# A change to a kernel

A Trainium2 kernel in Tile for eight cores. Each change is traced through the code before it is run; then its result is given, and at the end why.

## The inputs

From the reference program:

~~~python
kernel_name = 'mk_early_fusion_d1_tok_img1024_r4_d3165b'
~~~

The reference program's inputs, by name, type and shape, before any split over the cores:

~~~text
x: bfloat16 [8, 512, 256, 4]
txt: bfloat16 [8, 128, 256]
L0_tok_weight: bfloat16 [256, 4]
L0_tok_weighted_sum: bfloat16 [256, 256]
L0_attn_W_Q: bfloat16 [16, 64, 256]
L0_attn_b_Q: bfloat16 [16, 64]
L0_attn_W_K: bfloat16 [16, 64, 256]
L0_attn_b_K: bfloat16 [16, 64]
L0_attn_W_V: bfloat16 [16, 64, 256]
L0_attn_b_V: bfloat16 [16, 64]
L0_attn_W_O: bfloat16 [16, 256, 64]
L0_attn_b_O: bfloat16 [256]
L0_ffn_w_gate: bfloat16 [768, 256]
L0_ffn_w_up: bfloat16 [768, 256]
L0_ffn_w_down: bfloat16 [256, 768]
~~~

## The kernel

This version passes the check below.

~~~python
import concourse.bass as bass
import concourse.tile as tile
from concourse import mybir
from concourse.masks import make_identity
FP = mybir.dt.float32
BF = mybir.dt.bfloat16
I16 = mybir.dt.int16
U16 = mybir.dt.uint16
I8 = mybir.dt.int8
ALU = mybir.AluOpType
AF = mybir.ActivationFunctionType
AX = mybir.AxisListType
GROUPS = [list(range(8))]
T = 640
NT = 5
NH = 16
def input_shard_spec():
    m = ("core_a", "core_b", "hbm")
    return {"x": (m, None, None, None), "txt": (m, None, None)}
def kernel(tc, ins, outs):
    nc = tc.nc
    out = outs[0]
    from contextlib import ExitStack
    with ExitStack() as es:
        const = es.enter_context(tc.sbuf_pool(name="const", bufs=1))
        big = es.enter_context(tc.sbuf_pool(name="big", bufs=1))
        work = es.enter_context(tc.sbuf_pool(name="work", bufs=2))
        small = es.enter_context(tc.sbuf_pool(name="small", bufs=2))
        ps = es.enter_context(tc.psum_pool(name="ps", bufs=1))
        def psb(dt, name, shape):
            return ps.tile(shape, dt, name=name, tag="sc", bufs=2)
        def pss(dt, name, shape):
            return ps.tile(shape, dt, name=name, tag="acc", bufs=4)
        es.enter_context(tc.manual_schedule(engines={mybir.EngineType.PE, mybir.EngineType.Activation, mybir.EngineType.DVE, mybir.EngineType.Pool}))
        ws = const.tile([128, 2, 256], BF, name="ws")
        wt4 = const.tile([128, 2, 4], BF, name="wt4")
        xs = big.tile([128, 4, 1024], BF, name="xs", tag="t_xs")
        tx = const.tile([128, 256], BF, name="tx")
        wq = big.tile([128, 8, 256], BF, name="wq", tag="t_a")
        wk = big.tile([128, 8, 256], BF, name="wk", tag="t_b")
        wv = big.tile([128, 8, 256], BF, name="wv", tag="t_c")
        wo = big.tile([128, 2, 1024], BF, name="wo", tag="t_d")
        wg = big.tile([128, 6, 256], BF, name="wg")
        wu = big.tile([128, 6, 256], BF, name="wu")
        wd = big.tile([128, 2, 768], BF, name="wd")
        bqk = const.tile([16, 128], BF, name="bqk")
        bv = const.tile([128, 1024], BF, name="bv")
        bo = const.tile([128, 256], BF, name="bo")
        hkd = lambda a: a.rearrange("(j t) k d -> (t k) j d", t=2)
        xv = ins["x"].rearrange("b (p n) i d -> p (b n) (i d)", n=4)
        warm = const.tile([128, 512], BF, name="warm")
        nc.vector.memset(warm[:], 0.0)
        wp = ps.tile([128, 512], FP, name="warmp", tag="acc", bufs=4)
        for i in range(7):
            nc.tensor.matmul(wp[:], lhsT=warm[:, 0:128], rhs=warm[:], start=True, stop=True)
        wact = const.tile([1, 1], BF, name="wact")
        nc.scalar.activation(out=wact[:], in_=warm[0:1, 0:1], func=AF.Exp)
        nc.sync.dma_start(out=xs[:, 0, :], in_=xv[:, 0, :])
        nc.sync.dma_start(out=ws[:], in_=ins["L0_tok_weighted_sum"].rearrange("(c p) i -> p c i", p=128))
        nc.scalar.dma_start(out=wt4[:], in_=ins["L0_tok_weight"].rearrange("(c p) d -> p c d", p=128))
        nc.scalar.dma_start(out=tx[:], in_=ins["txt"].rearrange("b p d -> p (b d)"))
        for n in range(1, 4):
            nc.sync.dma_start(out=xs[:, n, :], in_=xv[:, n, :])
        nc.sync.dma_start(out=wq[:], in_=hkd(ins["L0_attn_W_Q"]))
        nc.sync.dma_start(out=wk[:], in_=hkd(ins["L0_attn_W_K"]))
        nc.gpsimd.dma_start(out=bqk[0:8, :], in_=ins["L0_attn_b_Q"].rearrange("(j t) k -> j (t k)", t=2))
        nc.gpsimd.dma_start(out=bqk[8:16, :], in_=ins["L0_attn_b_K"].rearrange("(j t) k -> j (t k)", t=2))
        nc.sync.dma_start(out=wv[:], in_=hkd(ins["L0_attn_W_V"]))
        nc.sync.dma_start(
            out=bv[:], in_=ins["L0_attn_b_V"].rearrange("h k -> (h k)").partition_broadcast(128))
        nc.sync.dma_start(out=wg[:], in_=ins["L0_ffn_w_gate"].rearrange("(c p) h -> p c h", p=128))
        nc.sync.dma_start(out=wu[:], in_=ins["L0_ffn_w_up"].rearrange("(c p) h -> p c h", p=128))
        wov = ins["L0_attn_W_O"].rearrange("h (c p) k -> p c h k", p=128)
        for c in range(2):
            nc.sync.dma_start(
                out=wo[:, c, :].rearrange("p (h k) -> p h k", h=16), in_=wov[:, c])
        nc.sync.dma_start(out=bo[:], in_=ins["L0_attn_b_O"][:].partition_broadcast(128))
        nc.sync.dma_start(out=wd[:], in_=ins["L0_ffn_w_down"].rearrange("(c p) i -> p c i", p=128))
        ident = const.tile([128, 128], BF, name="ident")
        make_identity(nc, ident[:])
        identf = const.tile([128, 128], FP, name="identf")
        nc.gpsimd.tensor_copy(out=identf[:], in_=ident[:])
        ones1 = const.tile([1, 128], FP, name="ones1")
        nc.gpsimd.memset(ones1[:], 1.0)
        mhalf = const.tile([128, 1], FP, name="mhalf")
        nc.gpsimd.memset(mhalf[:], -0.5)
        def copy(eng, out, in_):
            if eng == "act":
                nc.scalar.activation(out=out, in_=in_, func=AF.Copy)
            else:
                nc.vector.tensor_copy(out=out, in_=in_)
        def tr8(dst, srcs, eng, big_slot=True):
            n = len(srcs)
            p = psb(BF, "tr", [128, n * 128]) if big_slot else pss(BF, "tr", [128, n * 128])
            for i, b in enumerate(srcs):
                nc.tensor.transpose(p[:, i * 128:(i + 1) * 128], b, ident[:])
            copy(eng, dst, p[:])
        wc = big.tile([128, 2, 256, 4], BF, name="wc", tag="t_wc")
        wt4f = const.tile([128, 2, 4], FP, name="wt4f")
        nc.vector.tensor_copy(out=wt4f[:], in_=wt4[:])
        for c, d in ((0, 0), (0, 1), (0, 2), (0, 3), (1, 0)):
            nc.vector.tensor_scalar(out=wc[:, c, :, d], in0=ws[:, c, :], scalar1=wt4f[:, c, d:d + 1],
                                    scalar2=None, op0=ALU.mult)
        for c, d in ((1, 1), (1, 2), (1, 3)):
            nc.scalar.activation(out=wc[:, c, :, d], in_=ws[:, c, :], func=AF.Copy, scale=wt4f[:, c, d:d + 1])
        wcf = wc[:].rearrange("p c i d -> p c (i d)")
        wcT = big.tile([128, 8, 256], BF, name="wcT")
        h = big.tile([128, NT, 256], FP, name="h")
        xnT = big.tile([128, 2, T], BF, name="xnT", tag="t_xnT")
        lns = {}
        def ln_a(key, src):
            st = small.tile([128, 6], FP, name="st")
            nc.vector.bn_stats(out=st[:], in_=src)
            mv = small.tile([128, 2], FP, name="mv", bufs=3)
            nc.vector.bn_aggr(out=mv[:], in_=st[:])
            rs = small.tile([128, 1], FP, name="rs", bufs=3)
            ve = small.tile([128, 1], FP, name="ve")
            nc.vector.tensor_scalar(out=ve[:], in0=mv[:, 1:2], scalar1=1e-5, scalar2=None, op0=ALU.add)
            nc.gpsimd.tensor_tensor(out=rs[:], in0=ve[:], in1=mhalf[:], op=ALU.pow)
            lns[key] = (mv, rs, src)
        def ln_b(key):
            mv, rs, src = lns.pop(key)
            xn = work.tile([128, 256], BF, name="xn", tag="xn", bufs=3)
            nc.vector.tensor_scalar(out=xn[:], in0=src, scalar1=mv[:, 0:1], scalar2=rs[:],
                                    op0=ALU.subtract, op1=ALU.mult)
            xns[key] = xn
        def xn_transpose(n, xn, dstT, eng):
            p = pss(BF, "xntr", [128, 256])
            for c in range(2):
                nc.tensor.transpose(p[:, c * 128:(c + 1) * 128], xn[:, c * 128:(c + 1) * 128], ident[:])
            copy(eng, dstT[:, :, n * 128:(n + 1) * 128], p[:].rearrange("p (c t) -> p c t", c=2))
        xT = big.tile([128, 4, 8, 128], BF, name="xT", tag="t_xT")
        xns = {}
        def x_tr(n, eng):
            tr8(xT[:, n].rearrange("p k t -> p (k t)"), [xs[:, n, k * 128:(k + 1) * 128] for k in range(8)], eng)
        def tok(n):
            p = pss(FP, "hp", [128, 256])
            for k in range(8):
                nc.tensor.matmul(p[:], lhsT=xT[:, n, k, :], rhs=wcT[:, k, :], start=(k == 0), stop=(k == 7))
            ln_a(n, p[:])
            nc.scalar.activation(out=h[:, n, :], in_=p[:], func=AF.Copy)
        wqT = big.tile([128, 8, 2, 128], BF, name="wqT")
        wkT = big.tile([128, 8, 2, 128], BF, name="wkT")
        wvT = big.tile([128, 2, 1024], BF, name="wvT")
        bqkT = const.tile([128, 16], FP, name="bqkT")
        def w_tr(wT, w, hf, eng, big_slot=True):
            tr8(wT[:, 4 * hf:4 * hf + 4].rearrange("p j c m -> p (j c m)"),
                [w[:, j, c * 128:(c + 1) * 128] for j in range(4 * hf, 4 * hf + 4) for c in range(2)], eng, big_slot)
        def wc_tr(hf, eng):
            tr8(wcT[:, 4 * hf:4 * hf + 4].rearrange("p k o -> p (k o)"),
                [wcf[:, c, k * 128:(k + 1) * 128] for k in range(4 * hf, 4 * hf + 4) for c in range(2)], eng)
        nc.gpsimd.tensor_copy(out=h[:, 4, :], in_=tx[:])
        x_tr(0, "act")
        x_tr(1, "dve")
        wc_tr(0, "dve")
        wc_tr(1, "act")
        ln_a(4, h[:, 4, :])
        tok(0)
        ln_b(4)
        x_tr(2, "dve")
        tok(1)
        ln_b(0)
        x_tr(3, "act")
        xn_transpose(4, xns[4], xnT, "act")
        tok(2)
        ln_b(1)
        tok(3)
        xn_transpose(0, xns[0], xnT, "act")
        ln_b(2)
        w_tr(wqT, wq, 0, "act")
        xn_transpose(1, xns[1], xnT, "act")
        w_tr(wkT, wk, 0, "dve")
        ln_b(3)
        pb = pss(BF, "pb", [128, 16])
        nc.tensor.transpose(pb[:], bqk[:], ident[0:16, 0:16])
        nc.vector.tensor_copy(out=bqkT[:], in_=pb[:])
        xn_transpose(2, xns[2], xnT, "act")
        w_tr(wkT, wk, 1, "dve")
        xn_transpose(3, xns[3], xnT, "act")
        V = big.tile([128, NT, NH, 65], BF, name="V", tag="t_V")
        nc.gpsimd.memset(V[:, :, :, 64:65], 1.0)
        hs = (slice(0, 64), slice(64, 128))
        def v_tr(c):
            tr8(wvT[:, c, :], [wv[:, j, c * 128:(c + 1) * 128] for j in range(8)], "dve", big_slot=False)
        def vproj(half, s):
            p = pss(FP, "vp", [128, 512])
            for c in range(2):
                nc.tensor.matmul(p[:], lhsT=xnT[:, c, s * 128:(s + 1) * 128],
                                 rhs=wvT[:, c, half * 512:(half + 1) * 512], start=(c == 0), stop=(c == 1))
            nc.vector.tensor_tensor(
                out=V[:, s, half * 8:(half + 1) * 8, 0:64],
                in0=p[:].rearrange("p (h k) -> p h k", h=8),
                in1=bv[:, half * 512:(half + 1) * 512].rearrange("p (h k) -> p h k", h=8), op=ALU.add)
        QT, KT, pTs = {}, {}, {}
        def qk_chunks(j):
            QT[j] = work.tile([128, T], BF, name="QT")
            KT[j] = work.tile([128, T], BF, name="KT")
            res = []
            for i, (wT, t) in enumerate(((wkT, KT[j]), (wqT, QT[j]))):
                bcol = bqkT[:, (8 if i == 0 else 0) + j:(8 if i == 0 else 0) + j + 1]
                def f(wT=wT, t=t, bcol=bcol):
                    p = pss(FP, "qp", [128, 512])
                    for c in range(2):
                        nc.tensor.matmul(p[:], lhsT=wT[:, j, c, :], rhs=xnT[:, c, 0:512], start=(c == 0), stop=(c == 1))
                    nc.vector.tensor_scalar(out=t[:, 0:512], in0=p[:], scalar1=bcol, scalar2=None, op0=ALU.add)
                res.append((0.53, f))
            def rest():
                p = pss(FP, "qr", [128, 2, 128])
                for i, (wT, t) in enumerate(((wkT, KT[j]), (wqT, QT[j]))):
                    for c in range(2):
                        nc.tensor.matmul(p[:, i, :], lhsT=wT[:, j, c, :], rhs=xnT[:, c, 512:640], start=(c == 0), stop=(c == 1))
                for i, t in enumerate((KT[j], QT[j])):
                    nc.vector.tensor_scalar(out=t[:, 512:640], in0=p[:, i, :],
                                            scalar1=bqkT[:, (8 if i == 0 else 0) + j:(8 if i == 0 else 0) + j + 1],
                                            scalar2=None, op0=ALU.add)
            res.append((0.3, rest))
            return res
        def s_units(j):
            pT = pTs[j] = work.tile([128, NT, 2, T], BF, name="pT", tag="t_pT")
            res = []
            def main(s):
                p = psb(FP, "s", [128, 2, 512])
                for e in range(2):
                    nc.tensor.matmul(p[:, e, :], lhsT=KT[j][hs[e], s * 128:(s + 1) * 128], rhs=QT[j][hs[e], 0:512],
                                     start=True, stop=True)
                nc.scalar.activation(out=pT[:, s, :, 0:512], in_=p[:], func=AF.Exp, scale=0.125)
            def rem(a, b):
                p = psb(FP, "s", [128, 2, 512])
                for s in range(a, b):
                    for e in range(2):
                        nc.tensor.matmul(p[:, e, (s - a) * 128:(s - a + 1) * 128],
                                         lhsT=KT[j][hs[e], s * 128:(s + 1) * 128], rhs=QT[j][hs[e], 512:640],
                                         start=True, stop=True)
                nc.scalar.activation(
                    out=pT[:, a:b, :, 512:640].rearrange("p s e q -> p e s q"),
                    in_=p[:, :, 0:(b - a) * 128].rearrange("p e (s q) -> p e s q", s=b - a),
                    func=AF.Exp, scale=0.125)
            for s in range(NT):
                res.append(lambda s=s: main(s))
            res.append(lambda: rem(0, 4))
            res.append(lambda: rem(4, 5))
            return res
        rsum = const.tile([128, NH, NT], FP, name="rsum")
        ctxT = big.tile([128, 8, T], BF, name="ctxT", tag="t_ctxT")
        ctxs = {}
        def pv_chunks(j):
            ctxs[j] = work.tile([128, NT, 128], BF, name="ctx")
            res = []
            for e in range(2):
                hh = 2 * j + e
                box = {}
                for q in range(NT):
                    def f(q=q, e=e, hh=hh, box=box):
                        if q == 0:
                            box["p"] = pss(FP, "o", [128, NT, 65])
                        p = box["p"]
                        for s in range(NT):
                            nc.tensor.matmul(p[:, q, :], lhsT=pTs[j][:, s, e, q * 128:(q + 1) * 128], rhs=V[:, s, hh, :],
                                             start=(s == 0), stop=(s == NT - 1))
                        if q == NT - 1:
                            nc.vector.tensor_copy(out=rsum[:, hh, :].unsqueeze(2), in_=p[:, :, 64:65])
                            rc = small.tile([128, NT], FP, name="rc")
                            nc.vector.reciprocal(out=rc[:], in_=rsum[:, hh, :])
                            nc.vector.tensor_tensor(out=ctxs[j][:, :, e * 64:(e + 1) * 64], in0=p[:, :, 0:64],
                                                    in1=rc[:].unsqueeze(2).to_broadcast([128, NT, 64]), op=ALU.mult)
                    res.append((0.17, f))
            return res
        def ctx_tr(j):
            p = pss(BF, "ctr", [128, T])
            for n in range(NT):
                nc.tensor.transpose(p[:, n * 128:(n + 1) * 128], ctxs[j][:, n, :], ident[:])
            nc.vector.tensor_copy(out=ctxT[:, j, :], in_=p[:])
        wgT = big.tile([128, 2, 768], BF, name="wgT")
        wuT = big.tile([128, 2, 768], BF, name="wuT")
        wdT = big.tile([128, 6, 256], BF, name="wdT")
        woT = big.tile([128, 8, 256], BF, name="woT", tag="t_wc")
        dqs = {}
        def dq_views(w):
            return w[:].rearrange("p c i -> p (c i)").rearrange("p (n b) -> p n b", b=32)
        def dq_max(w, nm, part):
            f = dq_views(w)
            if part == 0:
                dqs[nm] = {"am": work.tile([128, 48], FP, name="am"), "rec": work.tile([128, 48], FP, name="rec")}
            am, rec = dqs[nm]["am"], dqs[nm]["rec"]
            b = slice(part * 16, part * 16 + 16)
            nc.vector.tensor_reduce(out=am[:, b], in_=f[:, b], axis=AX.X, op=ALU.max, apply_absolute_value=True)
            if part == 2:
                nc.vector.tensor_scalar(out=am[:], in0=am[:], scalar1=1.0 / 7.0, scalar2=1e-12, op0=ALU.mult, op1=ALU.max)
                nc.vector.reciprocal(out=rec[:], in_=am[:])
                y = dqs[nm]["y"] = work.tile([128, 48, 32], FP, name="y", bufs=1)
                nc.gpsimd.tensor_tensor(out=y[:], in0=f, in1=rec[:].unsqueeze(2).to_broadcast([128, 48, 32]), op=ALU.mult)
        def dq_round(w, nm, part):
            f = dq_views(w)
            if part == 0:
                dqs[nm]["z"] = work.tile([128, 48, 32], I8, name="z", bufs=1)
            y, z, am = dqs[nm]["y"], dqs[nm]["z"], dqs[nm]["am"]
            b = slice(part * 24, part * 24 + 24)
            nc.vector.tensor_scalar(out=z[:, b], in0=y[:, b], scalar1=-8.0, scalar2=7.0, op0=ALU.max, op1=ALU.min)
            if part == 1:
                nc.gpsimd.tensor_tensor(out=f, in0=z[:], in1=am[:].unsqueeze(2).to_broadcast([128, 48, 32]), op=ALU.mult)
        def gu_tr(w, wT, c, eng):
            tr8(wT[:, c, :], [w[:, j, c * 128:(c + 1) * 128] for j in range(6)], eng, big_slot=False)
        def d_tr(hf):
            tr8(wdT[:, 3 * hf:3 * hf + 3].rearrange("p c m -> p (c m)"),
                [wd[:, c, j * 128:(j + 1) * 128] for j in range(3 * hf, 3 * hf + 3) for c in range(2)], "dve", big_slot=False)
        def o_tr(hf):
            tr8(woT[:, 4 * hf:4 * hf + 4].rearrange("p c m -> p (c m)"),
                [wo[:, c, j * 128:(j + 1) * 128] for j in range(4 * hf, 4 * hf + 4) for c in range(2)], "dve", big_slot=False)
        for _, f in qk_chunks(0):
            f()
        hb = h
        hhi = big.tile([128, NT, 256], BF, name="hhi")
        hlo = big.tile([128, NT, 256], BF, name="hlo")
        def residual():
            nc.gpsimd.tensor_tensor(out=hb[:], in0=h[:], in1=bo[:].unsqueeze(1).to_broadcast([128, NT, 256]), op=ALU.add)
            nc.gpsimd.tensor_copy(out=hhi[:], in_=hb[:])
            nc.gpsimd.tensor_tensor(out=hlo[:], in0=hb[:], in1=hhi[:], op=ALU.subtract)
        for j in range(8):
            fill = []
            if j + 1 < 8:
                fill += qk_chunks(j + 1)
            if j == 0:
                fill += [(0.53, lambda: v_tr(0)), (0.53, lambda: v_tr(1))]
                fill += [(0.53, lambda s=s: vproj(0, s)) for s in range(NT)]
            if j == 1:
                fill += [(0.53, lambda: w_tr(wqT, wq, 1, "dve", False))]
            if j >= 1:
                pvc = pv_chunks(j - 1)
                if j >= 2:
                    pvc.insert(5, (0.33, lambda j=j: ctx_tr(j - 2)))
                fill += pvc
            if j in (1, 2):
                fill += [(0.53, lambda s=s: vproj(1, s)) for s in ((0, 1, 2) if j == 1 else (3, 4))]
            if j == 7:
                fill += [(0.53, lambda: o_tr(0)), (0.53, lambda: o_tr(1)), (0.33, lambda: ctx_tr(6))]
            side = []
            if 2 <= j <= 4:
                w, nm = ((wg, "g"), (wu, "u"), (wd, "d"))[j - 2]
                side += [lambda w=w, nm=nm, k=k: dq_max(w, nm, k) for k in range(3)]
            if 3 <= j <= 5:
                w, nm = ((wg, "g"), (wu, "u"), (wd, "d"))[j - 3]
                side = [lambda w=w, nm=nm, k=k: dq_round(w, nm, k) for k in range(2)] + side
            if j == 1:
                side += [residual]
            for i, f in enumerate(side):
                fill.insert(2 + (i * len(fill)) // len(side), (0.0, f))
            units = s_units(j)
            batches = [[u] for u in units]
            tot = sum(t for t, _ in fill)
            done = 0.0
            fi = 0
            for bi, b in enumerate(batches):
                for u in b:
                    u()
                goal = tot * (bi + 1) / 7
                while fi < len(fill) and (done < goal - 0.05 or bi == 6):
                    done += fill[fi][0]
                    fill[fi][1]()
                    fi += 1
        acc = []
        for g in range(2):
            p = psb(FP, "wop", [128, 2, 512])
            acc += [p[:, 0, 0:256], p[:, 1, 0:256]]
        acc.append(pss(FP, "wop4", [128, 256])[:])
        sigd = small.tile([1, 1], FP, name="sigd")
        nc.scalar.activation(out=sigd[:], in_=ones1[:, 0:1], func=AF.Sigmoid)
        def wo_part(n):
            nc.tensor.matmul(acc[n], lhsT=ident[:], rhs=hhi[:, n, :], start=True, stop=False)
            nc.tensor.matmul(acc[n], lhsT=ident[:], rhs=hlo[:, n, :], start=False, stop=False)
            for c in range(7):
                nc.tensor.matmul(acc[n], lhsT=ctxT[:, c, n * 128:(n + 1) * 128], rhs=woT[:, c, :], start=False, stop=False)
        wo_part(0)
        wo_part(1)
        for _, f in pv_chunks(7):
            f()
        for n in range(2, NT):
            wo_part(n)
        ctx_tr(7)
        h2 = big.tile([128, NT, 256], FP, name="h2")
        xn2T = big.tile([128, 2, T], BF, name="xn2T")
        pmx = small.tile([128, NT], FP, name="pmx")
        for n in range(NT):
            nc.tensor.matmul(acc[n], lhsT=ctxT[:, 7, n * 128:(n + 1) * 128], rhs=woT[:, 7, :], start=False, stop=True)
        nmr = {}
        def ln2_stats(n):
            st = small.tile([128, 6], FP, name="st")
            nc.vector.bn_stats(out=st[:], in_=acc[n])
            mv = small.tile([128, 2], FP, name="mv", bufs=3)
            nc.vector.bn_aggr(out=mv[:], in_=st[:])
            rs = small.tile([128, 1], FP, name="rs", bufs=3)
            ve = small.tile([128, 1], FP, name="ve")
            nc.vector.tensor_scalar(out=ve[:], in0=mv[:, 1:2], scalar1=1e-5, scalar2=None, op0=ALU.add)
            nc.gpsimd.tensor_tensor(out=rs[:], in0=ve[:], in1=mhalf[:], op=ALU.pow)
            nmr[n] = (mv, rs)
        def ln2_apply(n):
            mv, rs = nmr[n]
            nm = small.tile([128, 1], FP, name="nm", bufs=3)
            nc.vector.tensor_scalar(out=nm[:], in0=mv[:, 0:1], scalar1=rs[:], scalar2=-1.0, op0=ALU.mult, op1=ALU.mult)
            xn = xns[n] = work.tile([128, 256], BF, name="xn", tag="xn", bufs=3)
            nc.scalar.activation(out=xn[:], in_=acc[n], func=AF.Identity, scale=rs[:], bias=nm[:])
            nc.scalar.activation(out=h2[:, n, :], in_=acc[n], func=AF.Copy)
        def ln2_tail(n):
            xn_transpose(n, xns[n], xn2T, "act")
            nc.vector.tensor_reduce(out=pmx[:, n:n + 1], in_=xns[n][:], axis=AX.X, op=ALU.max, apply_absolute_value=True)
        gu = [lambda w=w, wT=wT, c=c: gu_tr(w, wT, c, "act") for w, wT in ((wg, wgT), (wu, wuT)) for c in range(2)]
        ln2_stats(0)
        for n in range(NT):
            if n + 1 < NT:
                ln2_stats(n + 1)
            ln2_apply(n)
            if n >= 1:
                ln2_tail(n - 1)
        ln2_tail(NT - 1)
        for g in gu:
            g()
        def global_scale(pm, name, fill=None):
            p1 = pss(FP, "gm1", [1, 128])
            nc.tensor.transpose(p1[:], pm, identf[:])
            mine = small.tile([1, 1], FP, name=name + "mine")
            nc.vector.tensor_reduce(out=mine[:], in_=p1[:], axis=AX.X, op=ALU.max)
            every = small.tile([1, 8], FP, name=name + "every")
            with tc.collective(replica_groups=GROUPS, shared_outs=[every[:]], sems=1) as cc:
                (recv,) = cc.sems
                inc = cc.remote_dma_broadcast_einops(every[:].unsqueeze(2), mine[:], remote_sem=recv, repeat="R p f -> S p R f")
                cc.wait_inc(recv, inc, acquire=[every[:]])
            if fill is not None:
                fill()
            p2 = pss(FP, "gm2", [128, 8])
            nc.tensor.matmul(p2[:], lhsT=ones1[:], rhs=every[:], start=True, stop=True)
            g = small.tile([128, 1], FP, name=name + "g")
            nc.vector.tensor_reduce(out=g[:], in_=p2[:], axis=AX.X, op=ALU.max)
            sc = small.tile([128, 1], FP, name=name + "sc")
            nc.vector.tensor_scalar(out=sc[:], in0=g[:], scalar1=1.0 / 32767.0, scalar2=1e-12, op0=ALU.mult, op1=ALU.max)
            inv = small.tile([128, 1], FP, name=name + "inv")
            nc.vector.reciprocal(out=inv[:], in_=sc[:])
            return sc, inv
        pmx1 = small.tile([128, 1], FP, name="pmx1")
        nc.vector.tensor_reduce(out=pmx1[:], in_=pmx[:], axis=AX.X, op=ALU.max)
        sx, ix = global_scale(pmx1[:], "x", fill=lambda: (d_tr(0), d_tr(1)))
        xi = big.tile([128, 2, T], I16, name="xi", tag="t_xnT")
        xq = big.tile([128, 2, T], BF, name="xq")
        for hf in range(2):
            sl = slice(hf * 320, (hf + 1) * 320)
            nc.vector.tensor_scalar(out=xi[:, :, sl], in0=xn2T[:, :, sl], scalar1=ix[:], scalar2=None, op0=ALU.mult)
            nc.vector.tensor_scalar(out=xq[:, :, sl], in0=xi[:, :, sl], scalar1=sx[:], scalar2=None, op0=ALU.mult)
        ga = big.tile([128, 6, T], BF, name="ga", tag="t_xs")
        up = big.tile([128, 6, T], BF, name="up", tag="t_xT")
        class AbsMax:
            def __init__(self, name):
                self.name, self.n = name, 0
                self.acc = small.tile([128, 6], FP, name=name + "acc")
            def add(self, t):
                nc.vector.tensor_reduce(out=self.acc[:, self.n:self.n + 1], in_=t, axis=AX.X, op=ALU.max,
                                        apply_absolute_value=True)
                self.n += 1
            def result(self):
                r = small.tile([128, 1], FP, name=self.name + "r")
                nc.vector.tensor_reduce(out=r[:], in_=self.acc[:], axis=AX.X, op=ALU.max)
                return r
        def proj(m, wT, dst, am):
            p = psb(FP, "gu", [128, 2, 512])
            for hf in range(2):
                for c in range(2):
                    nc.tensor.matmul(p[:, hf, 0:320], lhsT=wT[:, c, m * 128:(m + 1) * 128],
                                     rhs=xq[:, c, hf * 320:(hf + 1) * 320], start=(c == 0), stop=(c == 1))
            nc.scalar.activation(out=dst[:, m, :].rearrange("p (a b) -> p a b", a=2), in_=p[:, :, 0:320], func=AF.Copy)
            am.add(dst[:, m, :])
        amg, ams = AbsMax("g"), AbsMax("s")
        for m in range(6):
            proj(m, wgT, ga, amg)
        rg = amg.result()
        amu = AbsMax("u")
        class Skip:
            def add(self, t):
                pass
        def ups():
            for m in range(6):
                proj(m, wuT, up, amu if m < 4 else Skip())
        sg, ig = global_scale(rg[:], "g", fill=ups)
        gi = work.tile([128, 6, T], I16, name="gi", tag="t_pT")
        ui = big.tile([128, 6, T], I16, name="ui")
        sig = work.tile([128, 6, T], BF, name="sig", tag="t_pT")
        sq = big.tile([128, 6, T], U16, name="sq", tag="t_ctxT")
        gs = big.tile([128, 6, T], BF, name="gs", tag="t_V")
        def st2_a(m):
            nc.vector.tensor_scalar(out=gi[:, m], in0=ga[:, m], scalar1=ig[:], scalar2=None, op0=ALU.mult)
            nc.scalar.activation(out=sig[:, m], in_=gi[:, m], func=AF.Sigmoid, scale=sg[:])
        def st2_b(m):
            nc.vector.tensor_scalar(out=sq[:, m], in0=sig[:, m], scalar1=65536.0, scalar2=65535.0, op0=ALU.mult, op1=ALU.min)
            nc.vector.tensor_tensor(out=gs[:, m], in0=gi[:, m], in1=sq[:, m], op=ALU.mult)
            ams.add(gs[:, m])
        st2_a(0)
        st2_a(1)
        amu.add(up[:, 4])
        amu.add(up[:, 5])
        ru = amu.result()
        for m in range(6):
            if m + 2 < 6:
                st2_a(m + 2)
            st2_b(m)
        k2 = small.tile([128, 1], FP, name="k2")
        nc.vector.tensor_scalar(out=k2[:], in0=sg[:], scalar1=1.0 / 65536.0, scalar2=None, op0=ALU.mult)
        rs_ = ams.result()
        pm3 = small.tile([128, 1], FP, name="pm3")
        nc.vector.tensor_tensor(out=pm3[:], in0=rs_[:], in1=k2[:], op=ALU.mult)
        box = {}
        def uis():
            su, iu = box["u"] = global_scale(ru[:], "u")
            for m in range(6):
                if m % 3 == 2:
                    nc.scalar.activation(out=ui[:, m], in_=up[:, m], func=AF.Copy, scale=iu[:])
                else:
                    nc.vector.tensor_scalar(out=ui[:, m], in0=up[:, m], scalar1=iu[:], scalar2=None, op0=ALU.mult)
        s3, i3 = global_scale(pm3[:], "si", fill=uis)
        su, iu = box["u"]
        f3 = small.tile([128, 1], FP, name="f3")
        nc.vector.tensor_tensor(out=f3[:], in0=i3[:], in1=k2[:], op=ALU.mult)
        gq = big.tile([128, 6, T], I16, name="gq", tag="t_xs")
        op = big.tile([128, 6, T], BF, name="op", tag="t_xT")
        amo = AbsMax("o")
        for m in range(6):
            if m in (0, 3):
                nc.vector.tensor_scalar(out=gq[:, m], in0=gs[:, m], scalar1=f3[:], scalar2=None, op0=ALU.mult)
            else:
                nc.scalar.activation(out=gq[:, m], in_=gs[:, m], func=AF.Copy, scale=f3[:])
        for m in (0, 1, 3, 2, 4, 5):
            nc.vector.tensor_tensor(out=op[:, m], in0=gq[:, m], in1=ui[:, m], op=ALU.mult)
            amo.add(op[:, m])
        f4 = small.tile([128, 1], FP, name="f4")
        nc.vector.tensor_tensor(out=f4[:], in0=s3[:], in1=su[:], op=ALU.mult)
        ro = amo.result()
        pm4 = small.tile([128, 1], FP, name="pm4")
        nc.vector.tensor_tensor(out=pm4[:], in0=ro[:], in1=f4[:], op=ALU.mult)
        s4, i4 = global_scale(pm4[:], "so")
        f5 = small.tile([128, 1], FP, name="f5")
        nc.vector.tensor_tensor(out=f5[:], in0=i4[:], in1=f4[:], op=ALU.mult)
        oi = big.tile([128, 6, T], I16, name="oi", tag="t_ctxT")
        oq = big.tile([128, 6, T], BF, name="oq", tag="t_V")
        y = big.tile([128, NT, 256], BF, name="yout")
        every = work.tile([128, NT, 8, 256], BF, name="everyy", tag="t_evy", bufs=1)
        def quant(n):
            sl = slice(n * 128, (n + 1) * 128)
            nc.vector.tensor_scalar(out=oi[:, :, sl], in0=op[:, :, sl], scalar1=f5[:], scalar2=None, op0=ALU.mult)
            nc.vector.tensor_scalar(out=oq[:, :, sl], in0=oi[:, :, sl], scalar1=s4[:], scalar2=None, op0=ALU.mult)
        quant(0)
        quant(1)
        for n in range(NT):
            if n + 2 < NT:
                quant(n + 2)
            p = pss(FP, "dp", [128, 256])
            for m in range(6):
                nc.tensor.matmul(p[:], lhsT=oq[:, m, n * 128:(n + 1) * 128], rhs=wdT[:, m, :],
                                 start=(m == 0), stop=(m == 5))
            nc.vector.tensor_tensor(out=y[:, n, :], in0=p[:], in1=h2[:, n, :], op=ALU.add)
        with tc.collective(replica_groups=GROUPS, shared_outs=[every[:, n] for n in range(NT)], sems=NT) as cc:
            incs = []
            for n in range(NT):
                incs.append(cc.remote_dma_broadcast_einops(every[:, n], y[:, n, :], remote_sem=cc.sems[n], repeat="R p f -> S p R f"))
            for n in range(NT):
                cc.wait_inc(cc.sems[n], incs[n], acquire=[every[:, n]])
        xo = out[:, 0:512, :].rearrange("b (p n) d -> p n b d", n=4)
        for n in range(NT):
            nc.sync.dma_start(out=xo[:, n] if n < 4 else out[:, 512:640, :].rearrange("b p d -> p b d"), in_=every[:, n])
~~~

## The check

Each version is built for the chip and then run in the instruction-level simulator with its race detector on. The run must end, and the outputs must be finite and agree with the reference within bounds. A version can fail by a data race, a semaphore race, a deadlock, NaN or inf, wrong values, a read of memory that it has not written, or a refusal by the build. The simulator fills memory that was never written with NaN and refuses most reads of bytes that still belong to an earlier tile. Tile gives a tile its slot at its first write; tiles of one tag take their slots in the order in which the code first writes them, while other ready work may be reordered; a deadlock over slots is found when the kernel is built. The race detector takes semaphore waits and drains, with what follows from them, as order. Queue order serves between TensorE's matmuls and transposes, except in the row-tile case below; on another engine it does not order a compute instruction's write after an earlier compute instruction's read, whatever the distance. It also counts as data races, when nothing orders them, two engines on one PSUM bank and 32-partition quadrant, reads included; two matmuls from different row tiles of one tiling mode into one bank and quadrant; and two Pool instructions in which different Q7 cores both read or both write the same 16 partitions, the cores being counted from each operand's start partition. A wait on an engine's compute instruction covers its earlier compute instructions. Most reads of SBUF or PSUM bytes last written under another tensor's name are refused, padding included.

## Change 1, to the kernel above

~~~diff
--- before.py
+++ after.py
@@ -169,13 +169,12 @@
         ln_b(2)
         w_tr(wqT, wq, 0, "act")
         xn_transpose(1, xns[1], xnT, "act")
+        ln_b(3)
         w_tr(wkT, wk, 0, "dve")
-        ln_b(3)
         pb = pss(BF, "pb", [128, 16])
         nc.tensor.transpose(pb[:], bqk[:], ident[0:16, 0:16])
         nc.vector.tensor_copy(out=bqkT[:], in_=pb[:])
         xn_transpose(2, xns[2], xnT, "act")
-        w_tr(wkT, wk, 1, "dve")
         xn_transpose(3, xns[3], xnT, "act")
         V = big.tile([128, NT, NH, 65], BF, name="V", tag="t_V")
         nc.gpsimd.memset(V[:, :, :, 64:65], 1.0)
@@ -202,7 +201,10 @@
                     p = pss(FP, "qp", [128, 512])
                     for c in range(2):
                         nc.tensor.matmul(p[:], lhsT=wT[:, j, c, :], rhs=xnT[:, c, 0:512], start=(c == 0), stop=(c == 1))
-                    nc.vector.tensor_scalar(out=t[:, 0:512], in0=p[:], scalar1=bcol, scalar2=None, op0=ALU.add)
+                    if j == 0 and t is QT[j]:
+                        nc.scalar.activation(out=t[:, 0:512], in_=p[:], func=AF.Identity, bias=bcol)
+                    else:
+                        nc.vector.tensor_scalar(out=t[:, 0:512], in0=p[:], scalar1=bcol, scalar2=None, op0=ALU.add)
                 res.append((0.53, f))
             def rest():
                 p = pss(FP, "qr", [128, 2, 128])
@@ -225,7 +227,7 @@
                                      start=True, stop=True)
                 nc.scalar.activation(out=pT[:, s, :, 0:512], in_=p[:], func=AF.Exp, scale=0.125)
             def rem(a, b):
-                p = psb(FP, "s", [128, 2, 512])
+                p = psb(FP, "s", [128, 2, 512]) if b - a == 4 else pss(FP, "s1", [128, 2, 128])
                 for s in range(a, b):
                     for e in range(2):
                         nc.tensor.matmul(p[:, e, (s - a) * 128:(s - a + 1) * 128],
@@ -323,7 +325,7 @@
                 fill += [(0.53, lambda: v_tr(0)), (0.53, lambda: v_tr(1))]
                 fill += [(0.53, lambda s=s: vproj(0, s)) for s in range(NT)]
             if j == 1:
-                fill += [(0.53, lambda: w_tr(wqT, wq, 1, "dve", False))]
+                fill += [(0.53, lambda: w_tr(wqT, wq, 1, "dve", False)), (0.53, lambda: w_tr(wkT, wk, 1, "dve", False))]
             if j >= 1:
                 pvc = pv_chunks(j - 1)
                 if j >= 2:
@@ -345,15 +347,15 @@
             for i, f in enumerate(side):
                 fill.insert(2 + (i * len(fill)) // len(side), (0.0, f))
             units = s_units(j)
-            batches = [[u] for u in units]
+            batches = [units[0:2], units[2:4], units[4:7]]
             tot = sum(t for t, _ in fill)
             done = 0.0
             fi = 0
             for bi, b in enumerate(batches):
                 for u in b:
                     u()
-                goal = tot * (bi + 1) / 7
-                while fi < len(fill) and (done < goal - 0.05 or bi == 6):
+                goal = tot * (bi + 1) / 3
+                while fi < len(fill) and (done < goal - 0.05 or bi == 2):
                     done += fill[fi][0]
                     fill[fi][1]()
                     fi += 1
@@ -382,37 +384,38 @@
         for n in range(NT):
             nc.tensor.matmul(acc[n], lhsT=ctxT[:, 7, n * 128:(n + 1) * 128], rhs=woT[:, 7, :], start=False, stop=True)
         nmr = {}
-        def ln2_stats(n):
-            st = small.tile([128, 6], FP, name="st")
-            nc.vector.bn_stats(out=st[:], in_=acc[n])
-            mv = small.tile([128, 2], FP, name="mv", bufs=3)
-            nc.vector.bn_aggr(out=mv[:], in_=st[:])
-            rs = small.tile([128, 1], FP, name="rs", bufs=3)
-            ve = small.tile([128, 1], FP, name="ve")
-            nc.vector.tensor_scalar(out=ve[:], in0=mv[:, 1:2], scalar1=1e-5, scalar2=None, op0=ALU.add)
-            nc.gpsimd.tensor_tensor(out=rs[:], in0=ve[:], in1=mhalf[:], op=ALU.pow)
-            nmr[n] = (mv, rs)
-        def ln2_apply(n):
-            mv, rs = nmr[n]
-            nm = small.tile([128, 1], FP, name="nm", bufs=3)
-            nc.vector.tensor_scalar(out=nm[:], in0=mv[:, 0:1], scalar1=rs[:], scalar2=-1.0, op0=ALU.mult, op1=ALU.mult)
+        sts, mvs, ves, rss = {}, {}, {}, {}
+        def l_a(n):
+            sts[n] = small.tile([128, 6], FP, name="st2", bufs=NT)
+            nc.vector.bn_stats(out=sts[n][:], in_=acc[n])
+        def l_b(n):
+            mvs[n] = small.tile([128, 2], FP, name="mv2", bufs=NT)
+            nc.vector.bn_aggr(out=mvs[n][:], in_=sts[n][:])
+        def l_c(n):
+            ve = small.tile([128, 1], FP, name="ve2", bufs=NT)
+            nc.vector.tensor_scalar(out=ve[:], in0=mvs[n][:, 1:2], scalar1=1e-5, scalar2=None, op0=ALU.add)
+            rss[n] = small.tile([128, 1], FP, name="rs2", bufs=NT)
+            nc.gpsimd.tensor_tensor(out=rss[n][:], in0=ve[:], in1=mhalf[:], op=ALU.pow)
+        def l_d(n):
+            nm = small.tile([128, 1], FP, name="nm2", bufs=NT)
+            nc.vector.tensor_scalar(out=nm[:], in0=mvs[n][:, 0:1], scalar1=rss[n][:], scalar2=-1.0, op0=ALU.mult, op1=ALU.mult)
             xn = xns[n] = work.tile([128, 256], BF, name="xn", tag="xn", bufs=3)
-            nc.scalar.activation(out=xn[:], in_=acc[n], func=AF.Identity, scale=rs[:], bias=nm[:])
-            nc.scalar.activation(out=h2[:, n, :], in_=acc[n], func=AF.Copy)
-        def ln2_tail(n):
+            nc.scalar.activation(out=xn[:], in_=acc[n], func=AF.Identity, scale=rss[n][:], bias=nm[:])
+            if n >= 1:
+                l_t(n - 1)
+        def l_t(n):
             xn_transpose(n, xns[n], xn2T, "act")
+        def l_e(n):
             nc.vector.tensor_reduce(out=pmx[:, n:n + 1], in_=xns[n][:], axis=AX.X, op=ALU.max, apply_absolute_value=True)
-        gu = [lambda w=w, wT=wT, c=c: gu_tr(w, wT, c, "act") for w, wT in ((wg, wgT), (wu, wuT)) for c in range(2)]
-        ln2_stats(0)
-        for n in range(NT):
-            if n + 1 < NT:
-                ln2_stats(n + 1)
-            ln2_apply(n)
-            if n >= 1:
-                ln2_tail(n - 1)
-        ln2_tail(NT - 1)
-        for g in gu:
-            g()
+        for step in "a0 a1 b0 a2 c0 b1 a3 c1 b2 d0 a4 c2 d1 b3 e0 c3 d2 b4 e1 c4 d3 e2 d4 e3 e4".split():
+            {"a": l_a, "b": l_b, "c": l_c, "d": l_d, "e": l_e}[step[0]](int(step[1]))
+        l_t(NT - 1)
+        def after_ln2():
+            for n in range(NT):
+                nc.scalar.activation(out=h2[:, n, :], in_=acc[n], func=AF.Copy)
+            for c in range(2):
+                gu_tr(wg, wgT, c, "dve")
+                gu_tr(wu, wuT, c, "act")
         def global_scale(pm, name, fill=None):
             p1 = pss(FP, "gm1", [1, 128])
             nc.tensor.transpose(p1[:], pm, identf[:])
@@ -436,7 +439,7 @@
             return sc, inv
         pmx1 = small.tile([128, 1], FP, name="pmx1")
         nc.vector.tensor_reduce(out=pmx1[:], in_=pmx[:], axis=AX.X, op=ALU.max)
-        sx, ix = global_scale(pmx1[:], "x", fill=lambda: (d_tr(0), d_tr(1)))
+        sx, ix = global_scale(pmx1[:], "x", fill=after_ln2)
         xi = big.tile([128, 2, T], I16, name="xi", tag="t_xnT")
         xq = big.tile([128, 2, T], BF, name="xq")
         for hf in range(2):
@@ -474,6 +477,8 @@
             def add(self, t):
                 pass
         def ups():
+            d_tr(0)
+            d_tr(1)
             for m in range(6):
                 proj(m, wuT, up, amu if m < 4 else Skip())
         sg, ig = global_scale(rg[:], "g", fill=ups)
~~~

### Trace

1. Hunks in order.
- H1: `ln_b(3)` moves ahead of `w_tr(wkT, wk, 0, "dve")`; `w_tr(wkT, wk, 1, "dve")` leaves the prologue. Touches tag `xn` (3 slots), tag `sc`, `wkT[:, 4:8]`.
- H2: for j = 0 the Q bias-add of columns 0..511 goes to ScalarE with `AF.Identity, bias=bcol`.
- H3: `rem(4,5)` takes `pss(FP, "s1", [128, 2, 128])`, tag `acc` (4 slots), in place of the `sc` tile [128, 2, 512].
- H4: the `wkT` half-1 transposes join the j = 1 fill with `big_slot=False`.
- H5: seven batches become `units[0:2], units[2:4], units[4:7]`; the goal divides by 3 and the flush is at `bi == 2`.
- H6: LN2 is split into steps a to e with `bufs=NT` tiles; the `h2` copies and the wg/wu transposes go into `after_ln2`.
- H7: the fill of the first `global_scale` becomes `after_ln2`.
- H8: `d_tr(0)` and `d_tr(1)` move into `ups`.

2. H1, tag `xn`. First writes come in the order keys 4, 0, 1, 2, 3. The fifth, key 3, needs the slot of key 0, whose readers are the two transposes of `xn_transpose(0, xns[0], xnT, "act")`. That call stands before the new place of `ln_b(3)`, and those transposes wait for nothing written after it. The operands `mv` and `rs` of key 3 come from `tok(3)`, also earlier. The move closes.

3. H1 and H4: is `wkT[:, 4:8]` read before it is written? `qk_chunks(j + 1)` runs in loop j, so index 4 is first read in the fill of loop 3. Loops 0 to 2 read indices 1, 2 and 3, all in half 0, which the prologue still writes. The new half-1 transpose runs in loop 1, whose fill is emptied by `bi == 2`. Its PSUM tile is [128, 1024] bf16, 2048 bytes, exactly one bank of `acc`. The first read at loop 3 therefore follows the write.

4. H2. `t is QT[j]` is true for i = 1 only, since KT[0] is another tile. The ScalarE input is a PSUM fp32 bank, the bias is `bqkT[:, 0:1]`, a [128, 1] fp32 operand, and the output is bf16 in SBUF. The Trainium skill gives ACTIVATE as func(scale·in + bias) with a per-partition pointer bias, so the value equals the former add. `bqkT` is written from `pb` before `qk_chunks(0)` runs. Legal and the same value.

5. H3: bank layout of the scores. In `main`, `p` is [128, 2, 512] fp32. Each e row is 512·4 = 2048 bytes, so e = 0 fills one bank and e = 1 the next. In `rem(0,4)` the tile is the same: e = 0 writes columns 0..511 of the first bank and e = 1 those of the second.
For `rem(4,5)` the tile is now [128, 2, 128] fp32: e = 0 occupies bytes 0..511 and e = 1 bytes 512..1023. Both lie in one 2 KiB bank.

6. H3: which rows of the array write it? The call is `nc.tensor.matmul(p[:, e, ...], lhsT=KT[j][hs[e], ...], rhs=QT[j][hs[e], 512:640], start=True, stop=True)` with `hs = (slice(0, 64), slice(64, 128))`. For e = 0 the operands start at partition 0 with K = 64; for e = 1 they start at partition 64 with K = 64. The row position of a matmul follows from where its operands start in SBUF, so these are two row tiles of the 64-row mode. Both write output partitions 0..127, all four quadrants.
By hand for j = 0: s = 4 only. The first matmul is row tile 0 into bank B, bytes 0..511; the next instruction on TensorE is row tile 64 into bank B, bytes 512..1023. The same happens for j = 1 up to j = 7.

7. Is there an order between the two? Nothing stands between them, and both depend only on `KT[j]`, `QT[j]` and the slot. Queue order between TensorE instructions serves except across row tiles, and Tile adds no wait for two TensorE writes of one tile beyond queue order. The Trainium skill's PSUM page states that different row tiles may not access one bank at the same time, that software must keep them apart, and that such writes raise PSUM_COLLISION even at disjoint columns. Disjoint byte ranges do not save this pair. The race is present on every schedule, first at j = 0.

8. Does a build failure come before it? Slots of `acc`: an `o` tile from `pv_chunks` may stay open across a batch boundary, from q = 0 to q = 4. Only `s1` can come between on that tag, since the mains and `rem(0,4)` use `sc` and the `dq` and `residual` side items take no PSUM. `ctx_tr` is inserted at index 5, after the first `o` closes. So at most two of four slots are held together.
For `sc`, `units[4:7]` needs two tiles, each released by its own Exp, issued right after its matmuls. No wait runs backward.

9. H5, SBUF slots. `pT` of loop j needs the tile of j − 2, whose readers are `pv_chunks(j - 2)` in loop j − 1, flushed at `bi == 2`. `QT`/`KT` of j + 1 need those of j − 1, whose score matmuls all ended with loop j − 1. The last trip, j = 7, empties its fill of o_tr, PV and `ctx_tr(6)` before `wo_part`. No cycle.

10. H6, step order `... d0 a4 c2 d1 b3 e0 c3 d2 b4 e1 c4 d3 e2 d4 e3 e4`. `d3` writes the fourth `xn` and needs tile 0 released: its readers are `l_t(0)`, called in d1, and `e0`, both earlier. `d4` needs tile 1: `l_t(1)` in d2 and `e1`, both earlier. Each c precedes its d, each b its c, and each a its b. `st2`, `mv2`, `ve2`, `rs2` and `nm2` have five slots for five tiles. Every tile is written before its read.

11. H6 to H8. `after_ln2` copies `acc[n]` to `h2` on ScalarE while the `wop` tiles are still held. Their slots are next wanted by `proj`, written after that fill. `acc[4]` and `gm1` hold at most two `acc` slots, leaving two for `gu_tr`. `wgT` and `wuT` are written before `proj`; `wdT` is written in `ups`, well before the down projection. The small LN2 tiles add tens of bytes per partition, so no space question arises.

12. Weighing. The prologue move, the batches, the LN2 interleave and the moved transposes all close, and no deadlock or refusal shows in the printed lines. The fault that stands is `pss(FP, "s1", [128, 2, 128])`, which puts the two 64-row tiles of `rem(4,5)` into one PSUM bank with nothing ordering them. The forecast is that the build completes and the race detector reports a PSUM bank conflict between those two matmuls in the first head pair.

Verdict before the run: it fails with a data race (chance of passing: 4 in 100).

### Result

The version failed with a data race.

~~~text
concourse.bass_interp.WorkerRaceCondition: Worker process crashed during simulation: 1 (exit code 1), 2 (exit code 1), 3 (exit code 1), 4 (exit code 1), 5 (exit code 1), 6 (exit code 1), 7 (exit code 1), 8 (exit code 1)
Worker 1 raised bass_rust.PsumBankConflict: PSUM bank conflict (core 0): PE WRITE(s1_483) and the earlier PE WRITE(s1_483) both use PSUM bank 2, partitions 0-31, and nothing orders them: the earlier instruction is PE instruction #338 and engine PE is only synchronized with PE instructions through #308. PSUM collision: two Tensor Engine matmuls from different row tiles (stationary operands at SBUF partitions 0 and 64, tiling mode 64x128) write the same PSUM bank quadrant (partitions 0-127 and 0-127) without ordering. The PE array runs different row tiles of one tiling mode concurrently; on trn2 [cut]
Prior Instruction I-484 :  PE Matmult out=[dt.float32@s1_483_set:[[256, 128], [1, 128]]] in=[dt.bfloat16@QT_388_set+512:[[640, 64], [1, 128]], dt.bfloat16@KT_389_set+512:[[640, 64], [1, 128]]] start_tensor_calc=True stop_tensor_calc=True tile_size=(64, 128) tile_position=(0, 0) ldweights=False  layer=timed_kernel
Current Instruction I-485 :  PE Matmult out=[dt.float32@s1_483_set+128:[[256, 128], [1, 128]]] in=[dt.bfloat16@QT_388_set+41472:[[640, 64], [1, 128]], dt.bfloat16@KT_389_set+41472:[[640, 64], [1, 128]]] start_tensor_calc=True stop_tensor_calc=True tile_size=(64, 128) tile_position=(64, 0) ldweights=False  update:S[PE_88]+=2 layer=timed_kernel
Prior Instruction Traceback:
File "kernel.py", line 356, in kernel
u()
File "kernel.py", line 243, in <lambda>
res.append(lambda: rem(4, 5))
File "kernel.py", line 233, in rem
nc.tensor.matmul(p[:, e, (s - a) * 128:(s - a + 1) * 128],
~~~

## Trying a fix

Steps 5 to 7 found this fault: PE I-484 and I-485 write `s1_483` in PSUM bank 2 from row tiles at SBUF partitions 0 and 64, unordered. A repair needs one bank per row tile. Two `acc` tiles supply it and keep the change's relief of `sc`.

~~~diff
--- before.py
+++ after.py
@@ -228,5 +228,5 @@
                 nc.scalar.activation(out=pT[:, s, :, 0:512], in_=p[:], func=AF.Exp, scale=0.125)
             def rem(a, b):
-                p = psb(FP, "s", [128, 2, 512]) if b - a == 4 else pss(FP, "s1", [128, 2, 128])
+                p = psb(FP, "s", [128, 2, 512])
                 for s in range(a, b):
                     for e in range(2):
@@ -241,5 +241,11 @@
                 res.append(lambda s=s: main(s))
             res.append(lambda: rem(0, 4))
-            res.append(lambda: rem(4, 5))
+            def last():
+                for e in range(2):
+                    p = pss(FP, "s1", [128, 128])
+                    nc.tensor.matmul(p[:], lhsT=KT[j][hs[e], 512:640], rhs=QT[j][hs[e], 512:640],
+                                     start=True, stop=True)
+                    nc.scalar.activation(out=pT[:, 4, e, 512:640], in_=p[:], func=AF.Exp, scale=0.125)
+            res.append(last)
             return res
         rsum = const.tile([128, NH, NT], FP, name="rsum")
~~~

Each matmul of the last score block now owns a padded `acc` bank, so the row tiles never share one, and reuse of either slot waits for its Exp. The new risk is slots: an open `o` tile plus two `s1` tiles makes three of four, and both Exps follow at once. Values stay the same, since each Exp covers 128 columns of its own head. A second fault hidden behind the first, in the LN2 steps or the moved transposes, is the larger remaining risk. Chance of passing: 88 in 100.

The patched version was refused by the build.

~~~text
(TensorTensor: I-834)Source Kernel "test_kernel:timed_kernel"File "kernel.py",line 308 [INTERNAL_ERROR] [NCC_IBIR766] Instruction I-834 (TensorTensor) cannot run on engine Pool: the Pool engine does not support a mixed int/float TensorTensor (in0=int8, in1=float32). This is an instruction-specific engine requirement. Please check if the opcode is allowed to run on this engine with this exact instruction configuration. - Please open a support ticket at https:/issues/new. You may also be able to obtain more information using the 'XLA_IR_DEBUG' and 'XLA_HLO_DEBUG' environment variables.
~~~

### A second try, on top of the first

The run no longer reports the bank conflict on `s1_483`; the message shown is a build refusal of another line. I-834 is a TensorTensor on Pool with in0=int8 and in1=float32. Only the Pool multiply in `dq_round` has that pair: `z` is the `I8` tile and `am` is `FP`. The line stands in the printed kernel too, and neither change 1 nor the first patch touches it. The other Pool TensorTensors, `y`, `residual` and the `pow` lines, take float operands only. A repair can give Pool two floats and keep the rounding through `z`. The `y` tile is fp32 and free after both `dq_round` parts have read it, so VectorE can copy `z` back into it. Every int8 value is exact in fp32. One line serves all three weights, `g`, `u` and `d`.

~~~diff
--- before.py
+++ after.py
@@ -306,5 +306,6 @@
             nc.vector.tensor_scalar(out=z[:, b], in0=y[:, b], scalar1=-8.0, scalar2=7.0, op0=ALU.max, op1=ALU.min)
             if part == 1:
-                nc.gpsimd.tensor_tensor(out=f, in0=z[:], in1=am[:].unsqueeze(2).to_broadcast([128, 48, 32]), op=ALU.mult)
+                nc.vector.tensor_copy(out=y[:], in_=z[:])
+                nc.gpsimd.tensor_tensor(out=f, in0=y[:], in1=am[:].unsqueeze(2).to_broadcast([128, 48, 32]), op=ALU.mult)
         def gu_tr(w, wT, c, eng):
             tr8(wT[:, c, :], [w[:, j, c * 128:(c + 1) * 128] for j in range(6)], eng, big_slot=False)
~~~

The multiply now has the operand types of the Pool multiply that first fills `y`, fp32 scale included, so the refusal should go and the values stay. No space is added. The single `y` slot is now held until this Pool multiply has read it; the next weight's `y` is written by a later Pool instruction in program order, so no cycle arises. A further fault behind the build remains possible, but the LN2 steps and `acc` slots count out. Chance of passing: 87 in 100.

The patched version passed the check.

The pass confirms separate banks for the two row tiles and two float inputs for the Pool multiply, on this check; the patched version was not run on a chip. It cures both faults. It costs a second Exp and `acc` slot in `last`, and one VectorE copy per weight. "the operand types of the Pool multiply that first fills `y`" is false: that one reads bf16 `f`, the new one fp32 `y`. "A repair needs one bank per row tile" is too strict: an order between the two matmuls would also serve.

## Why change 1 failed

Row tiles of one tiling mode must not write one PSUM bank and quadrant without order. The rule stands in the check's own text and on the Trainium skill's PSUM page. Before the change, the same matmul line was safe because `[128, 2, 512]` places `e` = 1 2048 bytes further on, in the next bank.

The second rule is the build's: it can refuse a Pool TensorTensor that mixes an integer with a float input. The multiply in `dq_round` fell under it with `z` and `am`. The printed lines do not show why the first kernel, which has that line too, was built.

A chip would be harmed by the bank conflict: the page measures error 1004 from 4 fp32 columns per matmul, and here there are 128. This kernel was not run on a chip.

The trace in hindsight. Steps 5 to 7 decided the first failure.

Step 7 goes further than the page in "raise PSUM_COLLISION even at disjoint columns", though the checker bears it out here: the page measures disjoint columns only for pairs of different engines. For row tiles it forbids the same bank at the same time, which suffices.

Step 11 is false in "add tens of bytes per partition": 5·(24+8+4+4+4) = 220 bytes, 208 after dropping `nm` (3·4), before padding.

Step 12 says "no deadlock or refusal shows in the printed lines". The run of the first try was refused over the int8 multiply in `dq_round`, a line that the change left alone and that the first kernel shares.

The patched version keeps the three batches, the LN2 step string and `after_ln2`, so its pass covers them together; no run tested one of them alone.

To carry over. When a PSUM tile shrinks or changes tag, recompute the byte offset of each matmul output inside it. Outputs of different row tiles of one tiling mode (here operands at SBUF partitions 0 and 64) that share a PSUM quadrant need separate banks unless something orders them. Check also the input dtypes of each Pool TensorTensor: an integer beside a float can be refused by the build.
